# Splitting the window-entry computation into an early part in the first sweep and a late part before the second layer's aggregation

A Trainium2 kernel in raw Bass, reviewed for correctness before it was run.

## The reference

~~~python
import numpy as np
import jax
import jax.numpy as jnp
def _softmax(x, axis=-1):
    return jax.nn.softmax(x, axis=axis)
def _gelu(x):
    return jax.nn.gelu(x, approximate=True)
def _silu(x):
    return jax.nn.silu(x)
def _sigmoid(x):
    return jax.nn.sigmoid(x)
def _layernorm(x, axis=-1, eps=1e-05):
    m = jnp.mean(x, axis=axis, keepdims=True)
    v = jnp.var(x, axis=axis, keepdims=True)
    return (x - m) / jnp.sqrt(v + eps)
def _scatter_add(tgt, idx, src, axis=0):
    return tgt.at[idx].add(src)
def _segment_sum(src, seg, n):
    return jax.ops.segment_sum(src, seg, n)
kernel_name = 'mk_gnn_preln_d2_gnn_r8_4cfd62'
def setup_inputs(seed: int=0):
    np.random.seed(seed)
    _w = jnp.asarray
    def _rec_inputs():
        import jax
        import jax.numpy as jnp
        _gk = jax.random.key(seed)
        x = -0.0003713 + 1 * jax.random.normal(jax.random.fold_in(_gk, 1), (6250, 128), jnp.float32)
        src = jax.random.randint(jax.random.fold_in(_gk, 2), (200000,), 0, 6250, jnp.int32)
        dst = jnp.minimum((6250 * jax.random.uniform(jax.random.fold_in(_gk, 3), (200000,)) ** 2.0).astype(jnp.int32), 49999)
        _o = jnp.argsort(dst, stable=True)
        src = src[_o]
        dst = dst[_o]
        edge_attr_64 = 0.000102155 + 1.00015 * jax.random.normal(jax.random.fold_in(_gk, 11), (200000, 64), jnp.float32)
        edge_weight = jax.random.uniform(jax.random.fold_in(_gk, 13), (200000,), jnp.float32, 0.0, 0.999999)
        return (x, src, dst, edge_attr_64, edge_weight)
    x, src, dst, edge_attr_64, edge_weight = _rec_inputs()
    def _L0_gnn_setup():
        import jax, jax.numpy as jnp
        import numpy as np
        N_NODES = 12500
        N_EDGES = 62500
        IN_CH = 128
        EDGE_CH = 64
        def _glorot(key, shape):
            fan_in, fan_out = (shape[0], shape[1])
            lim = (6.0 / (fan_in + fan_out)) ** 0.5
            return jax.random.uniform(key, shape, jnp.float32, -lim, lim)
        key = jax.random.key(seed)
        ks = jax.random.split(key, 14)
        x = jax.random.normal(ks[0], (N_NODES, IN_CH), jnp.float32)
        edge_index = jax.random.randint(ks[1], (2, N_EDGES), 0, N_NODES, jnp.int64)
        edge_attr = jax.random.normal(ks[2], (N_EDGES, EDGE_CH), jnp.float32)
        timestamps = jax.random.uniform(ks[3], (N_EDGES,), jnp.float32)
        We1 = _glorot(ks[4], (EDGE_CH, 2 * EDGE_CH))
        be1 = jnp.zeros((2 * EDGE_CH,), jnp.float32)
        We2 = _glorot(ks[5], (2 * EDGE_CH, IN_CH))
        be2 = jnp.zeros((IN_CH,), jnp.float32)
        Wt = _glorot(ks[6], (1, IN_CH))
        bt = jnp.zeros((IN_CH,), jnp.float32)
        Wn1 = _glorot(ks[7], (2 * IN_CH, IN_CH))
        bn1 = jnp.zeros((IN_CH,), jnp.float32)
        Wn2 = _glorot(ks[8], (IN_CH, IN_CH))
        bn2 = jnp.zeros((IN_CH,), jnp.float32)
        return {'x': x, 'edge_index': edge_index, 'edge_attr': edge_attr, 'timestamps': timestamps, 'We1': We1, 'be1': be1, 'We2': We2, 'be2': be2, 'Wt': Wt, 'bt': bt, 'Wn1': Wn1, 'bn1': bn1, 'Wn2': Wn2, 'bn2': bn2}
    _L0_gnn_all = _L0_gnn_setup()
    _L0_gnn_in = {k: v for k, v in _L0_gnn_all.items() if k in ('We1', 'be1', 'We2', 'be2', 'Wt', 'bt', 'Wn1', 'bn1', 'Wn2', 'bn2')}
    del _L0_gnn_all
    def _L1_gnn_setup():
        import jax, jax.numpy as jnp
        import numpy as np
        N_NODES = 6250
        key = jax.random.key(seed)
        ks = jax.random.split(key, 5)
        d_in, d_out = (128, 128)
        x = jax.random.normal(ks[0], (N_NODES, d_in), dtype=jnp.float32)
        edge_index = jax.random.randint(ks[1], (2, 100000), 0, N_NODES, dtype=jnp.int64)
        W1 = jax.random.normal(ks[2], (d_in, d_out), dtype=jnp.float32) * (1.0 / np.sqrt(d_in))
        b1 = jnp.zeros((d_out,), dtype=jnp.float32)
        W2 = jax.random.normal(ks[3], (d_out, d_out), dtype=jnp.float32) * (1.0 / np.sqrt(d_out))
        b2 = jnp.zeros((d_out,), dtype=jnp.float32)
        return {'x': x, 'edge_index': edge_index, 'W1': W1, 'b1': b1, 'W2': W2, 'b2': b2}
    _L1_gnn_all = _L1_gnn_setup()
    _L1_gnn_in = {k: v for k, v in _L1_gnn_all.items() if k in ('W1', 'b1', 'W2', 'b2')}
    del _L1_gnn_all
    return {'x': x, 'src': src, 'dst': dst, 'edge_attr_64': edge_attr_64, 'edge_weight': edge_weight, 'L0_gnn_We1': _L0_gnn_in['We1'], 'L0_gnn_be1': _L0_gnn_in['be1'], 'L0_gnn_We2': _L0_gnn_in['We2'], 'L0_gnn_be2': _L0_gnn_in['be2'], 'L0_gnn_Wt': _L0_gnn_in['Wt'], 'L0_gnn_bt': _L0_gnn_in['bt'], 'L0_gnn_Wn1': _L0_gnn_in['Wn1'], 'L0_gnn_bn1': _L0_gnn_in['bn1'], 'L0_gnn_Wn2': _L0_gnn_in['Wn2'], 'L0_gnn_bn2': _L0_gnn_in['bn2'], 'L1_gnn_W1': _L1_gnn_in['W1'], 'L1_gnn_b1': _L1_gnn_in['b1'], 'L1_gnn_W2': _L1_gnn_in['W2'], 'L1_gnn_b2': _L1_gnn_in['b2']}
def reference(x, src, dst, edge_attr_64, edge_weight, L0_gnn_We1, L0_gnn_be1, L0_gnn_We2, L0_gnn_be2, L0_gnn_Wt, L0_gnn_bt, L0_gnn_Wn1, L0_gnn_bn1, L0_gnn_Wn2, L0_gnn_bn2, L1_gnn_W1, L1_gnn_b1, L1_gnn_W2, L1_gnn_b2):
    import jax
    import jax.numpy as jnp
    def _L0_gnn_ref(x, edge_index, edge_attr, timestamps, We1, be1, We2, be2, Wt, bt, Wn1, bn1, Wn2, bn2):
        import jax, jax.numpy as jnp
        import numpy as np
        N_NODES = 12500
        N_EDGES = 62500
        IN_CH = 128
        EDGE_CH = 64
        def _glorot(key, shape):
            fan_in, fan_out = (shape[0], shape[1])
            lim = (6.0 / (fan_in + fan_out)) ** 0.5
            return jax.random.uniform(key, shape, jnp.float32, -lim, lim)
        ts = timestamps[:, None]
        ef = jax.nn.relu(edge_attr @ We1 + be1) @ We2 + be2
        tw = jax.nn.sigmoid(ts @ Wt + bt)
        ef = ef * tw
        row, col = (edge_index[0], edge_index[1])
        combined = jnp.concatenate([x[row], ef], axis=1)
        msg = jax.nn.relu(combined @ Wn1 + bn1) @ Wn2 + bn2
        out = jax.ops.segment_sum(msg, col, num_segments=x.shape[0])
        return out + x
    def _L1_gnn_ref(x, edge_index, W1, b1, W2, b2):
        import jax, jax.numpy as jnp
        import numpy as np
        N_NODES = 6250
        src, dst = (edge_index[0], edge_index[1])
        agg = jax.ops.segment_sum(x[src], dst, num_segments=x.shape[0])
        h = x + agg
        h = jax.nn.relu(h @ W1 + b1)
        h = h @ W2 + b2
        return jax.nn.relu(h)
    edge_index = jnp.stack([src, dst])
    h = jnp.maximum(_layernorm(x, axis=-1), 0.0)
    x = x + _L0_gnn_ref(h, edge_index, edge_attr_64, edge_weight, L0_gnn_We1, L0_gnn_be1, L0_gnn_We2, L0_gnn_be2, L0_gnn_Wt, L0_gnn_bt, L0_gnn_Wn1, L0_gnn_bn1, L0_gnn_Wn2, L0_gnn_bn2)
    h = jnp.maximum(_layernorm(x, axis=-1), 0.0)
    x = x + _L1_gnn_ref(h, edge_index, L1_gnn_W1, L1_gnn_b1, L1_gnn_W2, L1_gnn_b2)
    return x
_drawn_inputs = setup_inputs
def setup_inputs(seed=0):
    import zlib
    import numpy as np
    out = dict(_drawn_inputs(seed))
    spreads = {'L0_gnn_be1': (0.0, 0.1),
     'L0_gnn_be2': (0.0, 0.1),
     'L0_gnn_bt': (0.0, 0.65),
     'L0_gnn_bn1': (0.0, 0.1),
     'L0_gnn_bn2': (0.0, 0.1),
     'L1_gnn_b1': (0.0, 2.0),
     'L1_gnn_b2': (0.0, 2.0)}
    factors = {'edge_weight': 45.774, 'L0_gnn_Wt': 7.198}
    for name, (base, spread) in spreads.items():
        noise = np.random.default_rng([zlib.crc32(name.encode()), seed]).standard_normal(out[name].shape)
        drawn = base * np.exp(spread * noise) if base else spread * noise
        out[name] = jnp.asarray(drawn.astype(out[name].dtype))
    for name, factor in factors.items():
        out[name] = (out[name] * factor).astype(out[name].dtype)
    return out
~~~

## The kernel before

This version passed the check below.

Parts that the change does not touch are left out, as marked.

~~~python
from contextlib import ExitStack
import concourse.bass as bass
from concourse import mybir
F32 = mybir.dt.float32
F32R = mybir.dt.float32r
BF16 = mybir.dt.bfloat16
F16 = mybir.dt.float16
I32 = mybir.dt.int32
ALU = mybir.AluOpType
ACT = mybir.ActivationFunctionType
AX = mybir.AxisListType
P = 128
D = 128
K_EDGE = 64
N_NODES = 6250
N_EDGES = 200000
EPS = 1e-5
NT = -(-N_NODES // P)
GT = 7
NG = NT // GT
N_PAD = NT * P
assert NG * GT == NT
TB = 4
BLK = TB * P
RING = 4
NPAIR = -(-N_EDGES // (2 * BLK * RING)) * RING
NBODY = NPAIR // RING
NB = 2 * NPAIR
NTILE = NB * TB
E_PAD = NTILE * P
W_LOG2 = 6
W = 1 << W_LOG2
ACC = N_PAD + W
NBP = 98
NBJ = NB // NBP
assert NBP * NBJ == NB
MAX_SWEEPS = N_PAD // W + 1
FULL_TILES = N_EDGES // P
TAIL = N_EDGES % P
assert TAIL in (0, 32, 64, 96)
CW = 10
TP = NT + NT % 2
CK = CW * TP
VTS = (6, 6, 4, 4)
VT1 = 4
VH = max(VTS) // 2
VH1 = VT1 // 2
CB = 12
LC = NBODY - 1
NW0 = RING * LC
NLB = NW0 // CB
NSTEP = NLB // 2
LBODY = 2 * NSTEP - 1
NWIN = NW0 + CB * NSTEP
NWG = 3
NH = NWIN // NWG
CSUM = CW * NT
C_NODES = NWIN * CW
assert NLB * CB == NW0 and 2 * NSTEP == NLB and NWG * NH == NWIN and NH <= P and CK <= 512 and LBODY + 1 < NBODY
assert len(VTS) == RING
ROUND = 1.5 * 2.0 ** 23
VISIT = 2048
MAX_VISITS = -(-NTILE // min(min(VTS), VT1))
assert all(v % 2 == 0 for v in VTS + (VT1,)) and NTILE < VISIT and VISIT * (NTILE + 1) < 2 ** 24
SLOTS = ((), (), (0, 1, 2), (3, 4, 5), (6, 7), (), (8, 9), (10, 11))
assert sum(SLOTS, ()) == tuple(range(CB))
NP3 = 3
NSLOT = 4
def gnn_program(nc, x, ea, ew, src, src_tiles, dst_tiles, dst_blocks, We1, be1, We2, be2, Wt, bt, Wn1, bn1, Wn2, bn2,
                W1, b1, W2, b2, out):
    ctx = ExitStack()
    with ctx:
        def sb(name, shape, dt=F32):
            return ctx.enter_context(nc.sbuf_tensor(name, shape, dt))
        def sem(name):
            return ctx.enter_context(nc.semaphore(name))
        def dram(name, shape, dt=F32):
            return nc.dram_tensor(name, shape, dt, kind="Internal").ap()
        table0 = dram("table0", (N_PAD, D))
        table1 = dram("table1", (N_PAD, NP3 * D), BF16)
        base_d = dram("base_d", (NB,), I32)
        great_d = dram("great_d", (NB,), I32)
        tleast_d = dram("tleast_d", (NTILE,), I32)
        tgreat_d = dram("tgreat_d", (NTILE,), I32)
# ... lines 85 to 110 left out
        EC = E_PAD // P
        CROW = CB * CW
        VP = max(max(VTS), VT1)
# ... lines 114 to 125 left out
        KEYS = 2 * (NTILE + VP)
# ... lines 127 to 163 left out
        RROW = RING * 2 * TB * D
        big = sb("big", [P, RROW * NP3 // 2])
        assert RROW * NP3 // 2 == RROW + 2 * 2 * TB * D
        rows = big[:, 0:RROW].rearrange("p (u q t d) -> p u q t d", u=RING, q=2, t=TB)
        msg = big[:, RROW:RROW + 2 * 2 * TB * D].rearrange("p (m q t d) -> p m q t d", m=2, q=2, t=TB)
        rows1 = big[:, :].bitcast(BF16).rearrange("p (u q t i d) -> p u q t i d", u=RING, q=2, t=TB, i=NP3)
        PARTS = NSLOT * GT * D * NP3 // 2
# ... lines 171 to 173 left out
        hot_words = hot[:, :, :, :, :].rearrange("p m q t w -> p (m q t w)")
        efs = [ef, arena[:, sum(sizes):sum(sizes) + 2 * BLK].rearrange("p (q c) -> p q c", q=2)]
        assert RING % 2 == 0
        lefts = [a[:, 0:GT * D].rearrange("p (t d) -> p t d", t=GT) for a in
                 (ef[:, :, :].rearrange("p q c -> p (q c)"), hot_words.bitcast(F32))]
        h_stages = [big[:, i * GT * D:(i + 1) * GT * D].rearrange("p (t d) -> p t d", t=GT) for i in (0, 1)]
        biases = [big[:, i * GT * D:(i + 1) * GT * D].rearrange("p (t d) -> p t d", t=GT) for i in range(4)]
        assert 4 * GT * D <= RROW
        half_at = RROW + 2 * TB * D - GT * D
        stages, stages2 = ([a[:, 0:GT * D].rearrange("p (t d) -> p t d", t=GT) for a in pair] for pair in (
            (big[:, RROW + 2 * TB * D:], big[:, half_at:]),
            (ef[:, :, :].rearrange("p q c -> p (q c)"), big[:, half_at - GT * D:])))
        assert NBJ * BLK + 2 * NB <= half_at - GT * D and PARTS <= RROW + 2 * 2 * TB * D
        dst_b = big[0:NBP, 0:NBJ * BLK].bitcast(I32).rearrange("p (j c) -> p j c", j=NBJ)
        tleast_all, tgreat_all = (nodes_flat[:, i * NTILE:(i + 1) * NTILE].bitcast(I32) for i in (0, 1))
        meets, firsts = (nodes_flat[:, i * NTILE:(i + 1) * NTILE] for i in (2, 3))
        assert 4 * NTILE <= NT * D and NTILE == EC
        hot_sum = sb("hot_sum", [P, 2, 2, W], F32R)
        cand_row, span_row = hot_words[0:1, 0:NB].bitcast(F32), hot_words[0:1, NB:2 * NB].bitcast(I32)
        hot1 = hot[:, 0, 0, :, :].rearrange("p t w -> p (t w)").bitcast(BF16).rearrange("p (q t w) -> p q t w", q=2, t=TB)
        BANK = 512
        ps = ctx.enter_context(nc.psum_tensor("ps", [P, 8 * BANK], F32))
        p_hid = [ps[:, q * BANK:(q + 1) * BANK] for q in (0, 1)]
        p_ef = [ps[:, q * BANK:(q + 1) * BANK] for q in (3, 4)]
        p_pre = [ps[:, q * BANK:(q + 1) * BANK] for q in (5, 6)]
        p_hid2, p_ef2, p_pre2 = (ps[:, q * BANK:(q + 2) * BANK] for q in (0, 3, 5))
        p_agg = ps[:, 7 * BANK:7 * BANK + 4 * W].rearrange("p (q s w) -> p q s w", q=2, s=2)
        p_iota = ps[:, 7 * BANK + 4 * W:7 * BANK + 5 * W]
        p_c = [ps[:, q * BANK:q * BANK + CK] for q in (0, 1)]
        p_c0 = ps[:, 2 * BANK:2 * BANK + CK]
        p_stored, p_own = (ps[:, q * BANK:q * BANK + CROW] for q in (2, 3))
        p_turn, p_prod = ([ps[:, q * BANK:q * BANK + GT * D].rearrange("p (t d) -> p t d", t=GT) for q in pair]
# ... lines 206 to 260 left out
        turned1 = sem("turned1")
        acc1_made = sem("acc1_made")
        idx1_loaded = [sem(f"idx1_loaded{u}") for u in range(RING)]
        gathered1 = [[sem(f"gathered1{u}{q}") for q in (0, 1)] for u in range(RING)]
        slot1_free = sem("slot1_free")
        hot1_made = sem("hot1_made")
        acc1_added = sem("acc1_added")
        tile_ends_loaded = sem("tile_ends_loaded")
        tile_up_made = sem("tile_up_made")
        win_made = sem("win_made")
        win_stored = sem("win_stored")
        win_loaded = sem("win_loaded")
        src_loaded = sem("src_loaded")
        c_hot = sem("c_hot")
        c_hot_free = sem("c_hot_free")
        c_built = sem("c_built")
        c_moved = sem("c_moved")
        c_stored = [sem(f"c_stored{i}") for i in (0, 1)]
        keys_moved = sem("keys_moved")
        sums_loaded = sem("sums_loaded")
        rows_done = sem("rows_done")
        rows_added = sem("rows_added")
        parts_first = sem("parts_first")
        left_made = sem("left_made")
        parts_second = sem("parts_second")
# ... lines 286 to 292 left out
        N_PARAMS = 14
# ... lines 294 to 304 left out
        def load_sums(engine, at):
            engine.dma_start(stored_sums.rearrange("p i a n -> p i (a n)"),
                             counts_d[bass.ds(at, CB), :, :].rearrange("w p c -> p w c")).then_inc(sums_loaded, 16)
        def group(ap, g):
            return ap[:, bass.ds(g * GT, GT)]
# ... lines 310 to 313 left out
        def _(sp):
# ... lines 315 to 318 left out
            sp.dma_start(wn1a[:, :], Wn1[0:D, :]).then_inc(wn1a_loaded, 16)
            sp.dma_start(bn1_r[:, :], bn1.rearrange("(a d) -> a d", a=1).to_broadcast([P, D])).then_inc(bn1_loaded, 16)
            sp.dma_start(dst_b, dst_blocks).then_inc(dst_loaded, 16)
            sp.dma_start(dst_t[:, :], dst_tiles).then_inc(dst_tiles_loaded, 16)
            for to, of in ((wn1b, Wn1[D:2 * D, :]), (we2, We2), (wn2, Wn2), (w1, W1), (w2, W2)):
                sp.dma_start(to[:, :], of).then_inc(params_loaded, 16)
            for q in (0, 1):
                sp.dma_start(we1[q * K_EDGE:(q + 1) * K_EDGE, :], We1).then_inc(params_loaded, 16)
# ... lines 327 to 329 left out
            for to, b in ((bn2_r, bn2), (b2_r, b2)):
                sp.dma_start(to[:, :], b.rearrange("(a d) -> a d", a=1).to_broadcast([P, D])).then_inc(params_loaded, 16)
            sp.dma_start(src_i, src_tiles).then_inc(src_loaded, 16)
            ew_v = ew.rearrange("p c -> (p c)").rearrange("(n c) -> n c", c=2 * BLK)
# ... lines 334 to 359 left out
            great_one = great_d.rearrange("(a n) -> a n", a=1)
            sp.dma_start(great_all[:, :], great_one.to_broadcast([P, NB])).then_inc(base_loaded, 16)
            sp.dma_start(base_all[:, :], one_row.to_broadcast([P, NB])).then_inc(base_loaded, 16)
            t0 = table0.rearrange("(p t) d -> p t d", t=NT)
            with sp.Fori(0, NG) as g:
                sp.wait_ge(nodes_made, g + 1)
                sp.dma_start(t0[:, bass.ds(g * GT, GT), :], nodes[:, bass.ds(g * GT, GT), :]).then_inc(table0_stored, 16)
            sp.wait_ge(table0_stored, 16 * NG)
            for to, of in ((tleast_all, tleast_d), (tgreat_all, tgreat_d)):
                sp.dma_start(to[0:NH, :], of.rearrange("(a n) -> a n", a=1).to_broadcast([NH, NTILE]))\
                  .then_inc(tile_ends_loaded, 16)
            for b in range(1, NBODY):
# ... lines 372 to 378 left out
                        for u in range(RING):
                            load_pair(b, s * NBODY + b, u, False)
            sp.wait_ge(acc_added, sweeps * NB)
            sp.dma_start(count_n[:, :], acc[0:1, 1, 0:N_PAD].rearrange("a (p t) -> a p t", t=NT)).then_inc(counts_moved, 16)
            sp.wait_ge(counts_moved, 16)
            for i in (0, 1):
                sp.wait_ge(c_stored[i], 16 + 16 * (NW0 // 2))
            load_sums(sp, 0)
            for u in range(RING):
                pair = start * RING + u
                sp.dma_start(idx[:, u, :], src[bass.ds(pair, 1), :, :].rearrange("a p t -> p (a t)"))\
                  .then_inc(idx1_loaded[u], 16)
            t1 = table1.rearrange("(p t) d -> p t d", t=NT)
            for g in range(NG):
                sp.wait_ge(parts_made, g + 1)
                sp.dma_start(t1[:, g * GT:(g + 1) * GT, :], parts[:, g % NSLOT].rearrange("p t i d -> p t (i d)"))\
                  .then_inc(table1_stored[g % NSLOT], 16)
            def load_indices(b, u, done):
                for q in (0, 1):
                    sp.wait_ge(gathered1[u][q], done * (16 * TB))
                pair = body_at(start, b) * RING + u
                sp.dma_start(idx[:, u, :], src[bass.ds(pair, 1), :, :].rearrange("a p t -> p (a t)"))\
                  .then_inc(idx1_loaded[u], 16)
            with sp.Fori(1, NSTEP) as k:
                for t in range(2 * RING):
                    b = k * 2 + (t // RING - 1)
                    load_indices(b, t % RING, b)
            with sp.Fori(LBODY, bodies) as b:
                for u in range(RING):
                    load_indices(b, u, b)
# ... lines 409 to 423 left out
        def _(pool):
            pool.memset(ident[:, :], 0.0).then_inc(consts_made, 1)
            pool.memset(ones[:, :].bitcast(F32), 1.0).then_inc(consts_made, 1)
            pool.iota(iota_s[:, :], pattern=[[1, W]], base=0, channel_multiplier=0,
                      allow_small_or_imprecise_dtypes=True).then_inc(consts_made, 1)
            for to, pattern, base, step in ((iota_b, [[1, P]], 0, 0), (iota_k, [[1, CK]], 0, 0),
                                            (blk_up, [[1, NB]], 1, 0),
                                            (win_low, [[0, 1]], 0, CW), (win_off, [[CK, NWIN]], 0, 0)):
                pool.iota(to[:, :], pattern=pattern, base=base, channel_multiplier=step,
                          allow_small_or_imprecise_dtypes=True).then_inc(consts_made, 1)
            pool.memset(zeros[:, :], 0.0).then_inc(consts_made, 1)
            pool.wait_ge(consts_made, 9)
            pool.affine_select(out=ident[:, :], in_=ident[:, :], compare_op=ALU.not_equal, fill=1.0,
                               base=0, pattern=[[-1, P]], channel_multiplier=1).then_inc(consts_made, 1)
            pool.iota(tile_up, pattern=[[1, NTILE]], base=1, channel_multiplier=0,
                      allow_small_or_imprecise_dtypes=True).then_inc(tile_up_made, 1)
            pool.memset(acc[:, :, :], 0.0).then_inc(acc_zeroed, 1)
            for g in range(NG):
                x_g = xs[:, g * GT:(g + 1) * GT, :]
                pool.wait_ge(normed, g + 1)
                pool.tensor_tensor(x_g, x_g, stages[g % 2], ALU.add).then_inc(xh_made, 1)
            def gather_block(table, to, u, q, landed):
                for t in range(TB):
                    at = q * TB + t
                    pool.indirect_dma_start(
                        to(u, q, t), None, table,
                        bass.IndirectOffsetOnAxis(ap=idx[:, u, at:at + 1], axis=0))\
                        .then_inc(landed[u][q], 16)
            def gather_pair(table, to, u, landed):
                for q in (0, 1):
                    gather_block(table, to, u, q, landed)
# ... lines 455 to 477 left out
            sweeps, start, total, bodies = load_params(pool)
            with pool.If(sweeps > 1):
                with pool.Fori(NBODY, sweeps * NBODY) as b:
                    gather_body(b)
            pool.wait_ge(counts_moved, 16)
            bn2_g = bn2_r[:, :].rearrange("p (a d) -> p a d", a=1).to_broadcast([P, GT, D])
            for g in range(NG):
                if g >= len(biases):
                    pool.wait_ge(x1_chain, g - len(biases) + 1)
                n = count_n[:, g * GT:(g + 1) * GT].rearrange("p (t a) -> p t a", a=1).to_broadcast([P, GT, D])
                pool.tensor_tensor(biases[g % len(biases)], bn2_g, n, ALU.mult).then_inc(bias_made, 1)
            pool.tensor_copy(keys1, keys0).then_inc(keys_moved, 1)
            for g in range(NG + 1):
                if g == 1:
                    pool.wait_ge(left_made, 1)
                    pool.tensor_copy(parts[:, 0, :, 1, :], lefts[0]).then_inc(parts_second, 1)
                if g < NG:
                    pool.wait_ge(normed1, g + 1)
                    if g >= NSLOT:
                        pool.wait_ge(table1_stored[g % NSLOT], 16 * (g // NSLOT))
                    pool.tensor_copy(parts[:, g % NSLOT, :, 0, :], nodes[:, g * GT:(g + 1) * GT, :]).then_inc(parts_first, 1)
                if g >= 2:
                    pool.wait_ge(left_made, g)
                    pool.tensor_copy(parts[:, (g - 1) % NSLOT, :, 1, :], lefts[(g - 1) % 2]).then_inc(parts_second, 1)
            for s in range(NSLOT):
# ... lines 503 to 510 left out
        def _(act):
# ... lines 512 to 531 left out
                v = tw[:, u, :, :].rearrange("p q c -> p (q c)")
                act.activation(v, v, ACT.Sigmoid, bias=bt_c, scale=wt_c).then_inc(tw_made, 2)
            def message(n, m):
                act.wait_ge(pre_made, n + 2)
                v = msg[:, m, :, :, :].rearrange("p q t d -> p (q t d)")
                act.activation(v, v, ACT.Relu).then_inc(msg_made, 2)
            def pair_step(b, u, since):
                n = b * (2 * RING) + 2 * u
                hidden(n, since == 0)
                weight(b, u)
                if since >= 2:
                    message(n - 4, u % 2)
            def pass_entries():
                act.wait_ge(win_made, NWG)
                for h in range(NWG):
                    act.dma_start(win_d[h * NH:(h + 1) * NH].rearrange("(p a) -> p a", a=1), win_i[0:NH, h:h + 1])\
                       .then_inc(win_stored, 16)
                act.wait_ge(win_stored, 16 * NWG)
                act.dma_start(win_row[:, :], win_d.rearrange("(a n) -> a n", a=1)).then_inc(win_loaded, 16)
            def store_counts(b, u):
                n = b * RING + (u - RING)
                act.wait_ge(c_built, n + 1)
                act.wait_ge(c_stored[u % 2], b * 32 + (u // 2 * 16 - 16))
                act.activation(count_stages[u % 2].rearrange("p (a n) -> p n a", n=CW),
                               p_c0.rearrange("p (n a) -> p n a", a=TP)[:, :, 0:NT], ACT.Copy).then_inc(c_moved, 1)
                act.wait_ge(c_moved, n + 2)
                act.dma_start(counts_d[bass.ds(early_group(b, u), 1), :, :].rearrange("a p c -> p (a c)"), count_stages[u % 2])\
                   .then_inc(c_stored[u % 2], 16)
            def sweep(s, counted):
                for u in range(RING):
                    pair_step(s * NBODY, u, u)
                if counted:
                    pass_entries()
                if counted:
                    for b in range(1, NBODY):
                        for u in range(RING):
                            pair_step(b, u, RING)
                            store_counts(b, u)
                else:
                    with act.Fori(1, NBODY) as b:
                        for u in range(RING):
                            pair_step(s * NBODY + b, u, RING)
                message(s * NB + (NB - 4), 0)
                message(s * NB + (NB - 2), 1)
            act.wait_ge(params_loaded, 16 * N_PARAMS)
            for i in (0, 1):
                act.sem_inc(c_stored[i], 16)
            sweep(0, True)
            act.wait_ge(sweeps_made, 1)
            sweeps, start, total, bodies = load_params(act)
# ... lines 582 to 587 left out
                    act.wait_ge(upd_mm, g - 1)
                act.activation(stages[g % 2], acc_group(g), ACT.Copy).then_inc(acc_staged, 1)
            root(2)
            act.wait_ge(stats_made, 2)
            act.wait_ge(keys_moved, 1)
            for g in range(NG):
                for u in range(GT):
                    t = g * GT + u
                    i = act.activation(nodes[:, t, :],
                                       xs[:, t, :], ACT.Relu,
                                       bias=shift[:, t:t + 1], scale=rstd[:, t:t + 1])
                i.then_inc(normed1, 1)
            def move_counts(k, which):
                for i in which:
                    act.wait_ge(c_built, k * CB + (NW0 + i + 1))
                    act.activation(own_sums[:, i, :, :].rearrange("p a n -> p n a"),
                                   p_c[i % 2].rearrange("p (n a) -> p n a", a=TP)[:, :, 0:NT], ACT.Copy).then_inc(c_moved, 1)
            def step(k, last):
                act.wait_ge(rows_done, k * 3 + 1)
                load_sums(act, k * (2 * CB) + CB)
                move_counts(k, sum(SLOTS[:5], ()))
                if not last:
                    act.wait_ge(rows_done, k * 3 + 2)
                    load_sums(act, k * (2 * CB) + 2 * CB)
                move_counts(k, sum(SLOTS[5:], ()))
            act.wait_ge(rows_done, 1)
            load_sums(act, CB)
            move_counts(0, range(CB))
            act.wait_ge(rows_done, 2)
            load_sums(act, 2 * CB)
            with act.Fori(1, NSTEP - 1) as k:
                step(k, False)
            step(NSTEP - 1, True)
            act.wait_ge(acc1_added, total * (2 * RING))
            act.wait_ge(rows_added, 3 * NSTEP + 1)
            for g in (0, 1):
                act.activation(h_stages[g], acc_group(g), ACT.Copy).then_inc(h_staged, 1)
# ... lines 625 to 632 left out
        def _(pe):
# ... lines 634 to 654 left out
            def hidden_products(b, u, n, first):
# ... lines 656 to 658 left out
                for q in (0, 1):
                    k = slice(q * K_EDGE, (q + 1) * K_EDGE)
                    pe.matmul(p_hid[q], we1[k, :], ea_s[k, u, :], start=True, stop=True).then_inc(hid_mm, 1)
            def edge_products(n, first):
                for q in (0, 1):
                    if q == 0:
                        pe.wait_ge(hid_made, n + 2)
                    if not first and q == 0:
                        pe.wait_ge(ef_made, n)
                    pe.matmul(p_ef[q], we2[:, :], hid[:, q, :], start=True, stop=True).then_inc(ef_mm, 1)
            def message_products(n, m, first):
                for q in (0, 1):
# ... lines 671 to 691 left out
            pe.reg_mov(seen, 0)
            def count_edges(win, moved, to, hots, keys, tiles, half):
                entry = pe.value_load(win_row[0:1, bass.ds(win, 1)], min_val=0, max_val=VISIT * (NTILE + 1) - 1)
                visits = nc.s_assert_within((entry // VISIT + (tiles - 1)) // tiles, 1, MAX_VISITS,
# ... lines 696 to 710 left out
            def pair_step(b, u, since, window=None):
# ... lines 712 to 719 left out
                edge_products(n, since == 0)
            def sweep(s, counted):
                for u in range(RING):
                    pair_step(s * NBODY, u, u)
                if counted:
                    pe.wait_ge(win_loaded, 16)
                if counted:
                    for b in range(1, NBODY):
# ... lines 728 to 743 left out
            with pe.If(sweeps > 1):
                with pe.Fori(1, sweeps) as s:
                    sweep(s, False)
            pe.wait_ge(c_moved, NW0 + 1)
            for g in range(NG):
                pe.wait_ge(acc_staged, g + 1)
# ... lines 750 to 763 left out
            def sum_rows(b, u):
                n = b * (2 * RING) + 2 * u
                pe.wait_ge(hot1_made, n + 2)
                for q in (0, 1):
                    pe.wait_ge(gathered1[u][q], b * (16 * TB) + 16 * TB)
                    for t in range(TB):
                        for p in range(NP3):
                            i = pe.matmul(p_agg[:, q, 0, :], rows1[:, u, q, t, p, :], hot1[:, q, t, :],
                                          start=(t == 0 and p == 0), stop=(t == TB - 1 and p == NP3 - 1))
                i.then_inc(slot1_free, 1)
            def count_late(k, i):
                count_edges(k * CB + (NW0 + i), k * CB + (NW0 + i), p_c[i % 2], hot_src1, hot_key1, VT1, VH1)
            def row_sums(to, sums):
                for a in range(NT):
                    m = pe.matmul(to, nodes[:, a, :], sums[:, :, a, :], start=(a == 0), stop=(a == NT - 1))
                m.then_inc(rows_done, 1)
            def stored_rows(l, added):
                pe.wait_ge(sums_loaded, l * 16 + 16)
                pe.wait_ge(rows_added, added)
                row_sums(p_stored, stored_sums)
            def own_rows(k, added):
                pe.wait_ge(c_moved, k * CB + (NW0 + CB + 1))
                pe.wait_ge(rows_added, added)
                row_sums(p_own, own_sums)
            pe.wait_ge(normed1, NG)
            stored_rows(0, 1)
            for u in range(RING):
                sum_rows(0, u)
                if u:
                    for i in range(4 * u - 4, 4 * u):
                        count_late(0, i)
                if u == RING - 1:
                    stored_rows(1, 2)
            with pe.Fori(1, NSTEP) as k:
                for t in range(2 * RING):
                    sum_rows(k * 2 + (t // RING - 1), t % RING)
                    if t == 0:
                        own_rows(k - 1, k * 3 - 2)
                    if t == 1:
                        stored_rows(k * 2, k * 3)
                    if t == 5:
                        stored_rows(k * 2 + 1, k * 3 + 2)
                    for i in SLOTS[t]:
                        count_late(k, i)
            own_rows(NSTEP - 1, 3 * NSTEP - 2)
            with pe.Fori(LBODY, total) as b:
                for u in range(RING):
                    sum_rows(b, u)
            pe.wait_ge(acc1_added, total * (2 * RING))
            pe.wait_ge(rows_added, 3 * NSTEP + 1)
            for g in range(NG + 1):
                if g < NG:
# ... lines 816 to 831 left out
        def _(dve):
# ... lines 833 to 907 left out
            iota_t, iota1_t = (p_iota.rearrange("p (a w) -> p a w", a=1).to_broadcast([P, n, W]) for n in (2 * TB, TB))
            def one_hot(to, iota, b, u, q):
                at = b * (RING * 2 * TB) + (2 * u + q) * TB
                r = rel[:, bass.ds(at, TB)].rearrange("p (t a) -> p t a", a=1).to_broadcast([P, TB, W])
# ... lines 912 to 942 left out
            def add_sums(total, blk, pairs):
                starts = [window_base(blk + q) for q in (0, 1)]
                dve.wait_ge(agg_mm, pairs)
                for q, at in enumerate(starts):
                    to = acc[:, :, bass.ds(at, W)]
                    dve.wait_ge(acc_added, total + q)
                    dve.tensor_tensor(to, p_agg[:, q, :, :], to, ALU.add).then_inc(acc_added, 1)
            def messages(n, s, b, u):
                dve.wait_ge(pre_mm, n + 2)
# ... lines 952 to 998 left out
            def edge_keys():
# ... lines 1000 to 1017 left out
                settle()
            def pair_step(s, b, u, since, counted=False):
                blk = b * (2 * RING) + 2 * u
                n = s * NB + blk
                if counted:
                    window_hots(window_entry(early_group(b, u), VTS[u]), hot_src0, hot_key0, src_b0, key0, VTS[u], VH)
                if since >= 2:
                    messages(n - 4, s, b if u >= 2 else b - 1, (u - 2) % RING)
                if since >= 3:
                    add_sums(n - 6, blk - 6, s * NPAIR + b * RING + (u - 2))
                if since >= 2:
                    pair_hots0(b if u >= 2 else b - 1, (u - 2) % RING)
                    sum_hots(n - 4, u % 2)
                weigh(n, u)
            def window_entries(h):
                w = slice(0, NH)
                low, high, first, last, n = (win_n[w, i:i + 1] for i in range(5))
                chain(dve.tensor_scalar(low, win_low[w, :], float(h * NH * CW), None, ALU.add))
                chain(dve.tensor_scalar(high, win_low[w, :], float(h * NH * CW + CW - 1), None, ALU.add))
                settle()
                chain(dve.tensor_scalar(meets[w, :], tleast_all[w, :], high, None, ALU.is_le))
                settle()
                chain(dve.scalar_tensor_tensor(out=meets[w, :], in0=tgreat_all[w, :], scalar=low, in1=meets[w, :],
                                               op0=ALU.is_ge, op1=ALU.mult))
                settle()
                chain(dve.scalar_tensor_tensor(out=firsts[w, :], in0=tile_up[w, :], scalar=-float(NTILE + 1), in1=meets[w, :],
                                               op0=ALU.add, op1=ALU.mult))
                settle()
                chain(dve.tensor_reduce(first, firsts[w, :], AX.X, ALU.min))
                chain(dve.tensor_tensor(meets[w, :], meets[w, :], tile_up[w, :], ALU.mult))
                settle()
                chain(dve.tensor_reduce(last, meets[w, :], AX.X, ALU.max))
                chain(dve.tensor_scalar(first, first, float(NTILE), None, ALU.add))
                settle()
                chain(dve.tensor_scalar(first, first, float(NTILE - 1), None, ALU.min))
                settle()
                chain(dve.tensor_tensor(n, last, first, ALU.subtract))
                settle()
                chain(dve.tensor_scalar(n, n, 1.0, float(VISIT), ALU.max, ALU.mult))
                settle()
                dve.tensor_tensor(win_i[w, h:h + 1], n, first, ALU.add).then_inc(win_made, 1)
            def sweep(s, counted):
                for u in range(RING):
                    pair_step(s, 0, u, u)
                    if counted and u < NWG:
                        window_entries(u)
                    if counted and u == NWG:
                        edge_keys()
                        dve.wait_ge(win_loaded, 16)
                if counted:
                    for b in range(1, NBODY):
                        for u in range(RING):
                            pair_step(s, b, u, RING, True)
                else:
                    with dve.Fori(1, NBODY) as b:
                        for u in range(RING):
                            pair_step(s, b, u, RING)
                messages(s * NB + (NB - 4), s, NBODY - 1, RING - 2)
                add_sums(s * NB + (NB - 6), NB - 6, s * NPAIR + (NPAIR - 2))
# ... lines 1077 to 1084 left out
            dve.wait_ge(tile_ends_loaded, 32)
            dve.wait_ge(tile_up_made, 1)
            dve.sem_inc(c_hot_free, 2)
            sweep(0, True)
# ... lines 1089 to 1123 left out
                    dve.wait_ge(parts_second, m + 1)
                    dve.tensor_tensor(parts[:, m % NSLOT, :, 2, :], lefts[m % 2], parts[:, m % NSLOT, :, 1, :],
                                      ALU.subtract).then_inc(parts_made, 1)
            for g in range(NG):
                dve.wait_ge(turned1, g + 1)
                dve.tensor_copy(acc_group(g), p_turn[g % 2]).then_inc(acc1_made, 1)
            chain(dve.tensor_scalar(dense_edges, dst_t[:, :], float(C_NODES), -float(2 * N_PAD), ALU.is_lt, ALU.mult))
            settle()
            chain(dve.tensor_tensor(rel[:, :], rel[:, :], dense_edges, ALU.add))
            chain(dve.tensor_copy(p_iota, iota_s[:, :]))
            settle()
            dve.wait_ge(acc1_made, NG)
            def add_sums1(starts, added, total, pairs):
                dve.wait_ge(rows_added, added)
                dve.wait_ge(slot1_free, pairs + RING)
                for q, at in enumerate(starts):
                    to = acc[:, 0, bass.ds(at, W)]
                    dve.wait_ge(acc1_added, total + q)
                    dve.tensor_tensor(to, p_agg[:, q, 0, :], to, ALU.add).then_inc(acc1_added, 1)
            def pair_hots(b, u):
                for q in (0, 1):
                    one_hot(hot1, iota1_t, b, u, q).then_inc(hot1_made, 1)
            def pair_bases(b, u):
                return [window_base(b * (2 * RING) + 2 * u + q) for q in (0, 1)]
            def pair_sums(starts, n, u, added):
                add_sums1(starts, added, n * (2 * RING) + 2 * u, n * RING + u + 1)
            dve.wait_ge(keys_moved, 1)
            for i in (0, 1):
                dve.wait_ge(c_stored[i], 16 + 16 * (NW0 // 2))
            dve.sem_inc(rows_added, 1)
            def add_rows(p_rows, done, at, blocks):
                dve.wait_ge(rows_done, done + 1)
                dve.wait_ge(acc1_added, blocks)
                to = acc[:, 0, bass.ds(at, CROW)]
                dve.tensor_tensor(to, p_rows, to, ALU.add).then_inc(rows_added, 1)
            def add_stored(l, done, blocks):
                add_rows(p_stored, done, l * CROW, blocks)
            def add_own(k, done, blocks):
                add_rows(p_own, done, k * CROW + NLB * CROW, blocks)
            def slot(k, b, u, windows, added):
                at = body_at(start, b)
                pair_hots(at, u)
                starts = pair_bases(at, u)
                for i in windows:
                    window_hots(window_entry(k * CB + (NW0 + i), VT1), hot_src1, hot_key1, src_b1, key1, VT1, VH1)
                pair_sums(starts, b, u, added)
            for u in range(RING):
                slot(0, 0, u, range(4 * u - 4, 4 * u) if u else (), 1 if u < 2 else 2)
                if u == 1:
                    add_stored(0, 0, 4)
            with dve.Fori(1, NSTEP) as k:
                for t in range(2 * RING):
                    b = k * 2 + (t // RING - 1)
                    slot(k, b, t % RING, SLOTS[t], k * 3 + (-1, 0, 1, 1, 2, 2, 2, 2)[t])
                    blocks = b * (2 * RING) + (2 * (t % RING) + 2)
                    if t == 0:
                        add_stored(k * 2 - 1, k * 3 - 2, blocks)
                    if t == 1:
                        add_own(k - 1, k * 3 - 1, blocks)
                    if t == 3:
                        add_stored(k * 2, k * 3, blocks)
            add_stored(NLB - 1, 3 * NSTEP - 2, LBODY * 2 * RING)
            dve.wait_ge(rows_added, 3 * NSTEP)
            add_own(NSTEP - 1, 3 * NSTEP - 1, LBODY * 2 * RING)
            with dve.Fori(LBODY, bodies) as b:
                for u in range(RING):
                    pair_hots(body_at(start, b), u)
                    pair_sums(pair_bases(body_at(start, b), u), b, u, 3 * NSTEP + 1)
            with dve.If(sweeps > 1):
                body = dve.alloc_register("body")
# ... lines 1194 to 1212 left out
def kernel(x, src, dst, edge_attr_64, edge_weight, **w):
# ... lines 1214 to 1237 left out
    args = {k: nc.dram_tensor(f"in_{k}", a.shape, mybir.dt.from_np(a.dtype), kind="ExternalInput").ap()
            for k, a in arrays.items()}
    out = nc.dram_tensor("out", (P, NT * D), F32, kind="ExternalOutput").ap()
# ... lines 1241 to 1244 left out
~~~

## The change

The first sweep needs entries only for the first `NW0 = 192` count windows; the other 96 are used in the second layer. The change computes two groups of `NH = 96` during the first body and defers the third group to just before the layer-1 aggregation. Tile ends are reloaded, and the tile index rebuilt, in the part of the arena that `own_sums` uses later. `pass_entries` takes a range and a semaphore, so each half of `win_row` is loaded and awaited separately, which takes vector work out of the start of the first sweep.

~~~diff
--- before.py
+++ after.py
@@ -53,11 +53,12 @@
 LBODY = 2 * NSTEP - 1
 NWIN = NW0 + CB * NSTEP
 NWG = 3
 NH = NWIN // NWG
+NWE = NW0 // NH
 CSUM = CW * NT
 C_NODES = NWIN * CW
-assert NLB * CB == NW0 and 2 * NSTEP == NLB and NWG * NH == NWIN and NH <= P and CK <= 512 and LBODY + 1 < NBODY
+assert NLB * CB == NW0 and 2 * NSTEP == NLB and NWG * NH == NWIN and NWE * NH == NW0 and NWG == NWE + 1 and NH <= P and CK <= 512 and LBODY + 1 < NBODY
 assert len(VTS) == RING
 ROUND = 1.5 * 2.0 ** 23
 VISIT = 2048
 MAX_VISITS = -(-NTILE // min(min(VTS), VT1))
@@ -185,8 +186,12 @@
             (ef[:, :, :].rearrange("p q c -> p (q c)"), big[:, half_at - GT * D:])))
         assert NBJ * BLK + 2 * NB <= half_at - GT * D and PARTS <= RROW + 2 * 2 * TB * D
         dst_b = big[0:NBP, 0:NBJ * BLK].bitcast(I32).rearrange("p (j c) -> p j c", j=NBJ)
         tleast_all, tgreat_all = (nodes_flat[:, i * NTILE:(i + 1) * NTILE].bitcast(I32) for i in (0, 1))
+        own_at = arena[:, KEYS:KEYS + 3 * NTILE]
+        tleast_late, tgreat_late = (own_at[:, i * NTILE:(i + 1) * NTILE].bitcast(I32) for i in (0, 1))
+        tile_up_late = own_at[:, 2 * NTILE:3 * NTILE]
+        assert 3 * NTILE <= CB * CSUM
         meets, firsts = (nodes_flat[:, i * NTILE:(i + 1) * NTILE] for i in (2, 3))
         assert 4 * NTILE <= NT * D and NTILE == EC
         hot_sum = sb("hot_sum", [P, 2, 2, W], F32R)
         cand_row, span_row = hot_words[0:1, 0:NB].bitcast(F32), hot_words[0:1, NB:2 * NB].bitcast(I32)
@@ -269,8 +274,10 @@
         tile_up_made = sem("tile_up_made")
         win_made = sem("win_made")
         win_stored = sem("win_stored")
         win_loaded = sem("win_loaded")
+        late_win_loaded = sem("late_win_loaded")
+        late_ends_loaded = sem("late_ends_loaded")
         src_loaded = sem("src_loaded")
         c_hot = sem("c_hot")
         c_hot_free = sem("c_hot_free")
         c_built = sem("c_built")
@@ -387,8 +394,11 @@
             for u in range(RING):
                 pair = start * RING + u
                 sp.dma_start(idx[:, u, :], src[bass.ds(pair, 1), :, :].rearrange("a p t -> p (a t)"))\
                   .then_inc(idx1_loaded[u], 16)
+            for to, of in ((tleast_late, tleast_d), (tgreat_late, tgreat_d)):
+                sp.dma_start(to[0:NH, :], of.rearrange("(a n) -> a n", a=1).to_broadcast([NH, NTILE]))\
+                  .then_inc(late_ends_loaded, 16)
             t1 = table1.rearrange("(p t) d -> p t d", t=NT)
             for g in range(NG):
                 sp.wait_ge(parts_made, g + 1)
                 sp.dma_start(t1[:, g * GT:(g + 1) * GT, :], parts[:, g % NSLOT].rearrange("p t i d -> p t (i d)"))\
@@ -486,8 +496,10 @@
                     pool.wait_ge(x1_chain, g - len(biases) + 1)
                 n = count_n[:, g * GT:(g + 1) * GT].rearrange("p (t a) -> p t a", a=1).to_broadcast([P, GT, D])
                 pool.tensor_tensor(biases[g % len(biases)], bn2_g, n, ALU.mult).then_inc(bias_made, 1)
             pool.tensor_copy(keys1, keys0).then_inc(keys_moved, 1)
+            pool.iota(tile_up_late, pattern=[[1, NTILE]], base=1, channel_multiplier=0,
+                      allow_small_or_imprecise_dtypes=True).then_inc(tile_up_made, 1)
             for g in range(NG + 1):
                 if g == 1:
                     pool.wait_ge(left_made, 1)
                     pool.tensor_copy(parts[:, 0, :, 1, :], lefts[0]).then_inc(parts_second, 1)
@@ -540,15 +552,16 @@
                 hidden(n, since == 0)
                 weight(b, u)
                 if since >= 2:
                     message(n - 4, u % 2)
-            def pass_entries():
-                act.wait_ge(win_made, NWG)
-                for h in range(NWG):
+            def pass_entries(begin, end, loaded):
+                act.wait_ge(win_made, end)
+                for h in range(begin, end):
                     act.dma_start(win_d[h * NH:(h + 1) * NH].rearrange("(p a) -> p a", a=1), win_i[0:NH, h:h + 1])\
                        .then_inc(win_stored, 16)
-                act.wait_ge(win_stored, 16 * NWG)
-                act.dma_start(win_row[:, :], win_d.rearrange("(a n) -> a n", a=1)).then_inc(win_loaded, 16)
+                act.wait_ge(win_stored, 16 * end)
+                act.dma_start(win_row[:, begin * NH:end * NH], win_d[begin * NH:end * NH].rearrange("(a n) -> a n", a=1))\
+                   .then_inc(loaded, 16)
             def store_counts(b, u):
                 n = b * RING + (u - RING)
                 act.wait_ge(c_built, n + 1)
                 act.wait_ge(c_stored[u % 2], b * 32 + (u // 2 * 16 - 16))
@@ -560,9 +573,9 @@
             def sweep(s, counted):
                 for u in range(RING):
                     pair_step(s * NBODY, u, u)
                 if counted:
-                    pass_entries()
+                    pass_entries(0, NWE, win_loaded)
                 if counted:
                     for b in range(1, NBODY):
                         for u in range(RING):
                             pair_step(b, u, RING)
@@ -596,8 +609,9 @@
                     i = act.activation(nodes[:, t, :],
                                        xs[:, t, :], ACT.Relu,
                                        bias=shift[:, t:t + 1], scale=rstd[:, t:t + 1])
                 i.then_inc(normed1, 1)
+            pass_entries(NWE, NWG, late_win_loaded)
             def move_counts(k, which):
                 for i in which:
                     act.wait_ge(c_built, k * CB + (NW0 + i + 1))
                     act.activation(own_sums[:, i, :, :].rearrange("p a n -> p n a"),
@@ -788,8 +802,10 @@
             pe.wait_ge(normed1, NG)
             stored_rows(0, 1)
             for u in range(RING):
                 sum_rows(0, u)
+                if u == 1:
+                    pe.wait_ge(late_win_loaded, 16)
                 if u:
                     for i in range(4 * u - 4, 4 * u):
                         count_late(0, i)
                 if u == RING - 1:
@@ -1028,9 +1044,9 @@
                 if since >= 2:
                     pair_hots0(b if u >= 2 else b - 1, (u - 2) % RING)
                     sum_hots(n - 4, u % 2)
                 weigh(n, u)
-            def window_entries(h):
+            def window_entries(h, tleast_all=tleast_all, tgreat_all=tgreat_all, tile_up=tile_up, meets=meets, firsts=firsts):
                 w = slice(0, NH)
                 low, high, first, last, n = (win_n[w, i:i + 1] for i in range(5))
                 chain(dve.tensor_scalar(low, win_low[w, :], float(h * NH * CW), None, ALU.add))
                 chain(dve.tensor_scalar(high, win_low[w, :], float(h * NH * CW + CW - 1), None, ALU.add))
@@ -1058,11 +1074,11 @@
                 dve.tensor_tensor(win_i[w, h:h + 1], n, first, ALU.add).then_inc(win_made, 1)
             def sweep(s, counted):
                 for u in range(RING):
                     pair_step(s, 0, u, u)
-                    if counted and u < NWG:
+                    if counted and u < NWE:
                         window_entries(u)
-                    if counted and u == NWG:
+                    if counted and u == NWE:
                         edge_keys()
                         dve.wait_ge(win_loaded, 16)
                 if counted:
                     for b in range(1, NBODY):
@@ -1132,8 +1148,11 @@
             chain(dve.tensor_tensor(rel[:, :], rel[:, :], dense_edges, ALU.add))
             chain(dve.tensor_copy(p_iota, iota_s[:, :]))
             settle()
             dve.wait_ge(acc1_made, NG)
+            dve.wait_ge(late_ends_loaded, 32)
+            dve.wait_ge(tile_up_made, 2)
+            window_entries(NWE, tleast_late, tgreat_late, tile_up_late, tleast_late.bitcast(F32), tgreat_late.bitcast(F32))
             def add_sums1(starts, added, total, pairs):
                 dve.wait_ge(rows_added, added)
                 dve.wait_ge(slot1_free, pairs + RING)
                 for q, at in enumerate(starts):
@@ -1167,8 +1186,10 @@
                 for i in windows:
                     window_hots(window_entry(k * CB + (NW0 + i), VT1), hot_src1, hot_key1, src_b1, key1, VT1, VH1)
                 pair_sums(starts, b, u, added)
             for u in range(RING):
+                if u == 1:
+                    dve.wait_ge(late_win_loaded, 16)
                 slot(0, 0, u, range(4 * u - 4, 4 * u) if u else (), 1 if u < 2 else 2)
                 if u == 1:
                     add_stored(0, 0, 4)
             with dve.Fori(1, NSTEP) as k:
~~~

## The check

The check is the build for the chip, then a run in the instruction-level simulator with its race detector on. The run must end, and the outputs must be finite and agree with the reference within bounds. The ways it can end:

A. it passes
B. a data race: two accesses to the same memory (SBUF, PSUM or DRAM) that nothing orders, a PSUM bank conflict among them
C. a semaphore race: a wait that different increments can meet, or an increment or clear that is not ordered with a wait and can change what the wait sees
D. deadlock or hang: instructions wait on each other for ever, whether the build finds the cycle, the simulator stops, or the run times out
E. NaN or inf turns up in an output or on the way
F. wrong values: finite, but they differ from the reference by more than the check allows
G. a read of memory that was never written or still holds another tile's data, or an access out of bounds
H. the build refuses the kernel: no space, an operand or instruction that the hardware rules do not allow, or a check of the builder such as low-precision accumulation
I. the chip stops the program with an error

## The review, before the run

Constants: `NT`=49, `NB`=392, `NTILE`=1568, `NBODY`=49, `LC`=48, `NW0`=192, `NSTEP`=8, `NWIN`=288, `NH`=96, so `NWE`=2 and `NWG`=3. The new asserts hold: 2·96=192, 3=2+1, and 3·1568=4704 ≤ 12·490=5880.

**Highest risk: the first body of the counted sweep, Vector against Scalar.** The change replaces `u == NWG` (3) with `u == NWE` (2) in Vector's `sweep`. The guarded block contains `edge_keys()` and also `dve.wait_ge(win_loaded, 16)`. Before, the wait came after `pair_step(s, 0, 3, 3)`, the last step of body 0. Now it comes after `pair_step(s, 0, 2, 2)` and ahead of step 3.

- `win_loaded` is raised only by Scalar's `pass_entries(0, NWE, win_loaded)`. Scalar reaches it after `for u in range(RING): pair_step(s * NBODY, u, u)`, so after all four of its own steps.
- Scalar's step u=3 has n=6 and since=3, so it runs `message(2, 1)`. That begins with `act.wait_ge(pre_made, n + 2)`, so it needs `pre_made >= 4`.
- `pre_made` covers the `msg` buffer that Scalar then rectifies in place. The producer's body is not shown. Vector's `messages(n, s, b, u)` waits on `pre_mm` and must be the one that combines the PSUM product with the gathered rows. Pool cannot read PSUM, and Scalar itself is the waiter.
- Vector calls `messages(n - 4, ...)` when `since >= 2`. Step u=2 (n=4) gives `messages(0)` and brings `pre_made` to 2. Step u=3 (n=6) gives `messages(2)` and brings it to 4.

Vector therefore stops after step 2 with `pre_made`=2, waiting for `win_loaded`. Scalar stops in step 3 waiting for `pre_made`=4, before it issues the `win_row` load. Each engine runs its own stream in order, and only semaphores connect them (the Trainium skill, "Trainium Architecture — The Big Picture"), so nothing lets either one past. In the old order `messages(2)` was issued before the wait, so Scalar could finish step 3.

**Other places, checked:**
- `win_made`: two increments early and one late, against waits for `end`=2 and `end`=3. `win_stored` reaches 32 and then 48, matching `16 * end`.
- `win_row` is split at column 192. Windows below `NW0` belong to the early groups, and `count_late` uses `NW0 + i` and up.
- Tensor and Vector both wait for `late_win_loaded` at u=1, ahead of the first late window, since u=0 has none.
- `late_ends_loaded`: two DMAs of 16 against a wait for 32. `tile_up_made`: second increment against a wait for 2.
- Late `window_entries` reuses the tile-end bytes as `meets` and `firsts`. `tleast` is consumed by the first comparison and `tgreat` by the second, before `firsts` is written. `settle()` separates the dependent steps, so the in-place use is sound.
- `own_sums` is first written by `move_counts` after `c_built`. That follows the late windows and so the last read of the tile ends.
- The late handover has no such cycle. SP issues the reload before its `parts_made` waits, and Scalar has already finished `normed1` when it waits for `win_made`=3.
- The arena layout is partly hidden. SP reloads after all `acc_added`, and `keys0` appears to lie in `nodes`, since Scalar waits for `keys_moved` before writing there. A conflict is possible but would come much later in the run.
- Dtypes: `tile_up_late` needs an F32 arena, which its use beside `ef` in `efs` supports. Two more semaphores and no new SBUF should fit.

The place that deserves the least trust is the moved block holding `edge_keys()` and the `win_loaded` wait.

Chances: A 4%, B 3%, C 1%, D 88%, E 0.5%, F 1.5%, G 1%, H 0.8%, I 0.2%.

Forecast: D.

## The result

The version deadlocked.

~~~text
DeadlockException: Deadlock detected!
simulate(): machine quiescent with 5 timeline(s) still parked — deadlock:
  core 0 I-11105: parked on SemWait { wait: SyncWait { sync_type: semaphore, id: 199, ant_name: Some("win_loaded"), wait_mode: sem_ge_imm, wait_value: Some(16), wait_reg: None }, receive_overhead_ns: 12 }
  core 0 I-147: parked on SemWait { wait: SyncWait { sync_type: semaphore, id: 159, ant_name: Some("ef_made"), wait_mode: sem_ge_imm, wait_value: Some(8), wait_reg: None }, receive_overhead_ns: 0 }
  core 0 I-2022: parked on SemWait { wait: SyncWait { sync_type: semaphore, id: 156, ant_name: Some("agg_mm"), wait_mode: sem_ge_imm, wait_value: Some(2), wait_reg: None }, receive_overhead_ns: 8 }
  core 0 I-27244: parked on SemWait { wait: SyncWait { sync_type: semaphore, id: 199, ant_name: Some("win_loaded"), wait_mode: sem_ge_imm, wait_value: Some(16), wait_reg: None }, receive_overhead_ns: 11 }
  core 0 I-8210: parked on SemWait { wait: SyncWait { sync_type: semaphore, id: 160, ant_name: Some("pre_made"), wait_mode: sem_ge_imm, wait_value: Some(4), wait_reg: None }, receive_overhead_ns: 4 }
  Core 0: DVE waits for ACT, ACT waits for DVE.
  The program has branches, so an instruction said to be still to come may never run.
  Core 0: DVE is stuck at I-27244 (EventSemaphore, just before kernel.py:970): win_loaded (Sem199) is 0 and must be >= 16. ACT I-8216 (DMACopy, kernel.py:562) would add 16, but comes 4 instructions after I-8210, where ACT is stuck.
  Core 0: ACT is stuck at I-8210 (EventSemaphore, just before kernel.py:549): pre_made (Sem160) is 2 and must be >= 4. DVE I-27246 (TensorTensor, kernel.py:970) would add 2, but comes 2 instructions after I-27244, where DVE is stuck; 202 more instructions would add to it.
  Core 0: PE is stuck at I-11105 (EventSemaphore, just before kernel.py:675): win_loaded (Sem199) is 0 and must be >= 16. ACT I-8216 (DMACopy, kernel.py:562) would add 16, but comes 4 instructions after I-8210, where ACT is stuck.
  Core 0: PL is stuck at I-2022 (EventSemaphore, just before kernel.py:458): agg_mm (Sem156) is 1 and must be >= 2. PE I-11130 (Matmult, kernel.py:703) would add 1, but comes 21 instructions after I-11105, where PE is stuck; 202 more instructions would add to it.
  Core 0: SP is stuck at I-147 (DMACopy, kernel.py:354): ef_made (Sem159) is 6 and must be >= 8. DVE I-27283 (TensorScalarPtr, kernel.py:985) would add 2, but comes 18 instructions after I-27244, where DVE is stuck; 200 more instructions would add to it.
~~~

## The repair

A later version passed the same check. Against the failing version:

~~~diff
--- before.py
+++ after.py
@@ -1071,19 +1071,19 @@
                 settle()
                 chain(dve.tensor_scalar(n, n, 1.0, float(VISIT), ALU.max, ALU.mult))
                 settle()
                 dve.tensor_tensor(win_i[w, h:h + 1], n, first, ALU.add).then_inc(win_made, 1)
             def sweep(s, counted):
                 for u in range(RING):
                     pair_step(s, 0, u, u)
                     if counted and u < NWE:
                         window_entries(u)
-                    if counted and u == NWE:
+                    if counted and u == RING - 1:
                         edge_keys()
                         dve.wait_ge(win_loaded, 16)
                 if counted:
                     for b in range(1, NBODY):
                         for u in range(RING):
                             pair_step(s, b, u, RING, True)
                 else:
                     with dve.Fori(1, NBODY) as b:
                         for u in range(RING):
~~~

## Why

The fault is the changed condition `if counted and u == NWE:` in Vector's `sweep`. It guards `edge_keys()` and `dve.wait_ge(win_loaded, 16)`. `NWE` is 2 where `NWG` was 3, so the wait moved from after the last step of body 0 to before it.

**Vector, in code order.** Steps u=0 and u=1 each run `pair_step` and then `window_entries(u)`. Step u=2 runs `pair_step`, whose `messages(n - 4, ...)` with n=4 is `messages(0)`. Then come `edge_keys()` and the wait on `win_loaded`. Only after that wait does step u=3 run, with n=6, and call `messages(2)`.

**Scalar, in code order.** Its `sweep` runs all four `pair_step` calls first. Step u=3 runs `message(2, 1)`, which begins with `act.wait_ge(pre_made, n + 2)`, so it needs 4. Only afterwards comes `pass_entries(0, NWE, win_loaded)`, whose last DMA raises `win_loaded`.

**The cycle.** Vector waits for `win_loaded` >= 16. The increment stands in Scalar's stream behind Scalar's wait for `pre_made` >= 4. The increment from 2 to 4 stands in Vector's stream behind Vector's wait for `win_loaded`.

The tool gives the same two edges with the same numbers. Vector is at I-27244 with `win_loaded` 0, and its next `pre_made` increment, I-27246, comes 2 instructions later. Scalar is at I-8210 with `pre_made` 2, and its DMA I-8216 comes 4 instructions later.

**The other three parked engines are victims.**
- Tensor also stands at a `win_loaded` wait, in code order its `pe.wait_ge(win_loaded, 16)` after its own four steps.
- Pool waits for `agg_mm` >= 2, whose increment is behind Tensor's wait.
- SP waits for `ef_made` >= 8, whose increment is behind Vector's wait.

**Why the old version ran.** `u == NWG` placed the block after u=3 only because `NWG` (3) equals `RING - 1`. The number of window groups and the position of the wait were two separate facts sharing one constant. Lowering the group count was right for `u < NWE` and wrong for the position of the wait.

**The repair** is one line, `if counted and u == RING - 1:`. Vector now runs step u=3 before the wait, so `messages(2)` brings `pre_made` to 4. Scalar leaves `message(2, 1)`, reaches `pass_entries` and loads `win_row`, and the load lets Vector and Tensor go on. The needed increment is issued before the wait, so this cures the cycle and hides nothing. The guard `u < NWE` stays as the change made it, and so do the split `pass_entries`, the late reload of tile ends, and `late_win_loaded`. The repaired version passed with all of them, so none was at fault.

**Not settled.** The repair moves `edge_keys()` back together with the wait. The order of waits says that the wait alone closes the cycle, so `edge_keys()` could probably stay at u=2 with only the wait at u=3; not run. Calling Scalar's `pass_entries` before its step u=3 should also break the cycle; not run.

## On a chip

It would hang a chip too: each engine runs its own instruction stream and only semaphores connect them, so neither wait could ever be met, and the execute would end in a timeout. This rests on the Trainium skill, "Trainium Architecture — The Big Picture", for the streams and on "Debugging Trainium Hangs" for unsatisfiable waits as a cause of hangs. No chip run is shown.

## The review in hindsight

The review was right in letter and cause. The deciding step was to place the moved wait in Vector's order and the load in Scalar's order: "Vector therefore stops after step 2 with `pre_made`=2, waiting for `win_loaded`. Scalar stops in step 3 waiting for `pre_made`=4". The tool reports exactly those values.

The body of `messages` was only partly printed, so its increment of `pre_made` had to be inferred. The review did so by elimination: Pool cannot read PSUM and Scalar is the waiter. The tool names a Vector `TensorTensor` as the instruction that would add 2.

One small omission: it does not mention Tensor's own `pe.wait_ge(win_loaded, 16)`, which parks Tensor as well, though that wait is not part of the cycle. Its reserve about the hidden arena layout is not what stopped this version; the repaired version keeps that layout and passed, which shows only that no check fired on it.

## What to carry to other kernels

When a constant is replaced throughout a kernel, check each use for what it means: a loop bound that counts work and a step index that places a wait may have agreed only by coincidence. For every wait that moves earlier, list the increments its own engine would have issued before it, and see whether the engine that must satisfy the wait needs one of them first. Writing the two streams side by side, with the semaphore value at each wait, shows such a cycle before any run.
